# A change to a kernel

A Trainium2 kernel in raw Bass. Each change is traced through the code before it is run; then its result is given, and at the end why.

## The inputs

From the reference program:

~~~python
kernel_name = 'mk_seq_preln_d2_jaxref_r4_cd4da0'
~~~

The reference program's inputs, by name, type and shape:

~~~text
L0_attn_x: float32 [8, 1024, 256]
L0_attn_w_qkv: float32 [768, 256]
L0_attn_w_o: float32 [256, 256]
L0_attn_ln1_g: float32 [256]
L0_attn_ln1_b: float32 [256]
L0_attn_ln2_g: float32 [256]
L0_attn_ln2_b: float32 [256]
L0_attn_mlp_w1: float32 [1024, 256]
L0_attn_mlp_b1: float32 [1024]
L0_attn_mlp_w2: float32 [256, 1024]
L0_attn_mlp_b2: float32 [256]
L0_ffn_W_r: float32 [256, 256]
L0_ffn_W_k: float32 [256, 256]
L0_ffn_W_v: float32 [256, 256]
L0_ffn_mu_r: float32 [256]
L0_ffn_mu_k: float32 [256]
L1_attn_in_proj_w: float32 [1024, 256]
L1_attn_conv_w: float32 [512, 1, 4]
L1_attn_x_proj_w: float32 [96, 512]
L1_attn_dt_proj_w: float32 [512, 64]
L1_attn_dt_proj_b: float32 [512]
L1_attn_A_log: float32 [512, 16]
L1_attn_D: float32 [512]
L1_attn_out_proj_w: float32 [256, 512]
L1_ffn_Wr: float32 [256, 8]
L1_ffn_br: float32 [8]
L1_ffn_W1: float32 [8, 256, 1024]
L1_ffn_b1: float32 [8, 1024]
L1_ffn_W2: float32 [8, 1024, 256]
L1_ffn_b2: float32 [8, 256]
~~~

## The kernel

This version passes the check below. Parts that the changes do not touch are left out, as marked.

~~~python
from contextlib import ExitStack
import concourse.bass as bass
from concourse import mybir
ALU = mybir.AluOpType
ACT = mybir.ActivationFunctionType
AX = mybir.AxisListType
F32 = mybir.dt.float32
BF16 = mybir.dt.bfloat16
U32 = mybir.dt.uint32
P = 128
CREDIT = 4
class Sem:
    def __init__(self, nc, ctx, name, per=1, step=1):
        self.sem = ctx.enter_context(nc.semaphore(name))
        self.per, self.step = per, step
    def at(self, i, k=1):
        return self.sem, (CREDIT + i * self.per + k) * self.step
class Use:
    def __init__(self, bank, n, f):
        self.bank, self.n, self.f = bank, n, f
ATT, LAG, RING = 2.2, 2, 4
QUAD = 4
AHEAD, SUM_AT, GATE_AT = 4, 3, 4
TILES = 64
VECTOR_TILE = 3
STEPS = {
    "head": [3] * 4,
    "front": [4] + [1] * 4 + [1.5] * 2 + [ATT] * (32 + LAG + 1)
    + [3, 3, 3, 4, 4, 4, 3.5, 3.5, 3, 4, 10, 2, 2, 3, 3, 3, 3],
    "middle": [1.7] * 8 + [3.4] * 4 + [4] + [1] * 4 + [4, 4],
    "scan": [1.5] * (TILES + GATE_AT),
    "back": [3.5, 3.5, 3, 3, 3],
    "route": [10],
    "expert": ([1.7] * 8 + [7] * 2) * 2,
}
ATT0 = 7
AFTER = ATT0 + 32 + LAG + 1
def uses_of(stage, step):
    if stage == "front":
        if step == 0:
            return [("t1.0", 0), ("t1.1", 1)]
        if step < 5:
# ... lines 43 to 59 left out
            7: [("m1", 1)],
            10: [("t3.0", 0), ("t3.1", 1)],
            11: [("rk0", 2), ("rk1", 3)],
            12: [("rr0", 0), ("rr1", 1)],
            13: [("rv0", 2), ("rv1", 3)],
            16: [("t4.0", 0), ("t4.1", 1)],
        }.get(step - AFTER, [])
    if stage == "middle":
        if step < 4:
            return [(f"x{step}", (2, 3, 0, 1)[step])]
        if step < 8:
            return [(f"z{step - 4}", (6, 7, 2, 3)[step - 4])]
        if step < 12:
            return [(f"c{step - 8}", (0, 1, 6, 7)[step - 8])]
        if step == 12:
            return [("low", 2)]
        if step < 17:
            return [(f"dt{step - 13}", (3, 0, 1, 6)[step - 13])]
        return []
    if stage == "scan":
        out = [("c", 7), ("b", 7)] if step == 0 else []
        if step == 0:
            out += [("d0", 4), ("d1", 5)]
        elif step + 1 < TILES:
            out.append((f"d{step + 1}", 4 + (step + 1) % 2))
        if step >= 3 + SUM_AT and (step - 3 - SUM_AT) % 16 == 0 and step < TILES:
            out.append((f"y{(step - 3 - SUM_AT) // 16}", 6))
        return out
    if stage == "back":
# ... lines 89 to 95 left out
def weave(long, short, long_cost, short_cost):
    flat = [[(s, i, k) for s, i in run for k in range(len(STEPS[s]))] for run in (long, short)]
    order, spent, at = [], [0.0, 0.0], 0
    for s in flat[0]:
        order.append(s)
        spent[0] += STEPS[s[0]][s[2]]
        while at < len(flat[1]) and spent[1] / short_cost < spent[0] / long_cost:
            order.append(flat[1][at])
            spent[1] += STEPS[flat[1][at][0]][flat[1][at][2]]
            at += 1
    return order + flat[1][at:]
# ... lines 107 to 120 left out
def build_block_stack(nc, d):
    BATCH, SEQ, D = d["x"].shape
    KD = D // P
    GT = 4
    G = GT * P
    GROUPS = SEQ // G
    HEADS, HD = 16, 16
    WINDOW = 128
    FF = d["mlp_w1T"].shape[1]
    KF = FF // P
    ED = d["out_wT"].shape[0]
    KE = ED // P
    NS = d["A_log"].shape[1]
    RANK = d["dt_wT"].shape[0]
    TAPS = d["conv_w"].shape[1]
    EXPERTS, _, MFF = d["W1"].shape
    KM = MFF // P
    EPS = 1e-5
    MASKED = -1e30
    QSCALE = float(HD) ** -0.5
    PAIRS = HEADS // 2
    EL = P // NS
# ... lines 143 to 145 left out
    uses = {}
    for stage, i, step in order:
        for name, bank in uses_of(stage, step):
# ... lines 149 to 151 left out
    with ExitStack() as ctx:
        def sb(name, shape, dt=F32):
            return ctx.enter_context(nc.sbuf_tensor(name, shape, dt))
        banks = [ctx.enter_context(nc.psum_tensor(f"bank{i}", [P, 512], F32)) for i in range(8)]
        filled = [ctx.enter_context(nc.semaphore(f"filled{i}")) for i in range(8)]
        drained = [ctx.enter_context(nc.semaphore(f"drained{i}")) for i in range(8)]
        def free(u):
            return drained[u.bank], CREDIT + u.n
        def full(u):
            return filled[u.bank], CREDIT + u.f + 1
        def gone(u):
            return drained[u.bank], CREDIT + u.n + 1
# ... lines 164 to 166 left out
        w_2 = sb("w_2", [P, KF, D])
        w_r = sb("w_r", [P, KD, D])
        w_k = sb("w_k", [P, KD, D])
        w_v = sb("w_v", [P, KD, D])
        w_in = sb("w_in", [P, KD, 2 * ED])
        w_x = sb("w_x", [P, KE, RANK + 2 * NS])
        w_dt = sb("w_dt", [RANK, ED])
        w_out = sb("w_out", [P, KE, D])
        w_route = sb("w_route", [P, KD, EXPERTS])
        b_route = sb("b_route", [1, EXPERTS])
        vecs = sb("vecs", [P, 64])
        conv_w = sb("conv_w", [P, KE, TAPS])
        conv_diag = sb("conv_diag", [P, KE, TAPS, P])
        a_rep = sb("a_rep", [P, TILES])
        pick_b = sb("pick_b", [RANK + 2 * NS, 2, NS, EL])
        own_row = sb("own_row", [P, EL])
        sum_n = sb("sum_n", [P, 4, 32])
        b2_rows = sb("b2_rows", [P, D])
        ident = sb("ident", [P, P])
        band = sb("band", [P, 2, P])
        band_first = sb("band_first", [P, 2, P])
        ones_row = sb("ones_row", [1, P])
        power = sb("power", [P, GT])
        col = {}
        at_col = 0
# ... lines 192 to 211 left out
        TURNED = 6
        region_f = sb("region_f", [P, KF * G])
        q_own = region_f[:, 0:2048].rearrange("p (k a t) -> p k a t", k=KD, a=2)
        prob = region_f[:, 2048:4096].rearrange("p (r a k) -> p r a k", r=RING, a=2)
        hT = region_f[:, 0:KF * G].rearrange("p (f t) -> p f t", t=G)
        mixT = region_f[:, 0:4 * G].rearrange("p (a k t) -> p a k t", a=2, k=KD)
        diff = region_f[:, 4 * G:6 * G].rearrange("p (k t) -> p k t", k=KD)
        xp_tail = sb("xp_tail", [P, KE, TAPS - 1])
        zs = sb("zs", [P, KE, G])
        xc = sb("xc", [P, KE, G])
        dbc = sb("dbc", [RANK + 2 * NS, G])
        delta = sb("delta", [P, KE, G])
        u = sb("u", [P, KE, G])
        state = sb("state", [P, TILES])
        region_s = sb("region_s", [P, 8 * G])
        xpT = region_s[:, 0:KE * (TAPS - 1 + G)].rearrange("p (e t) -> p e t", e=KE)
        d_rows = sb("d_rows", [P, 6, G])
        D_RING, U_RING = 6, 12
        b_rows = sb("b_rows", [P, G])
        c_rows = sb("c_rows", [P, G])
        x3 = sb("x3", [P, GROUPS, GT, D])
        y4T = sb("y4T", [P, KD, SEQ])
        sums = sb("sums", [P, GROUPS, KD])
        mean = sb("mean", [P, KD])
        scores = sb("scores", [1, 8])
        top = sb("top", [1, 8])
        top_i = sb("top_i", [1, 8], U32)
        e_b1 = sb("e_b1", [P, KM])
        e_b2 = sb("e_b2", [1, D])
        delta_dram = nc.dram_tensor("delta_dram", (2, ED, G), F32, kind="Internal").ap()
        u_dram = nc.dram_tensor("u_dram", (2, ED, G), F32, kind="Internal").ap()
        s_w = ctx.enter_context(nc.semaphore("weights_landed"))
        s_pool = ctx.enter_context(nc.semaphore("gpsimd_constants"))
        s_diag = ctx.enter_context(nc.semaphore("conv_diag_built"))
        s_a = ctx.enter_context(nc.semaphore("a_log_landed"))
        s_act = ctx.enter_context(nc.semaphore("a_rep_built"))
        s_chain = ctx.enter_context(nc.semaphore("constants_step"))
        s_dve = ctx.enter_context(nc.semaphore("vector_constants"))
        sems = []
        def sem(name, per=1, step=1):
            s = Sem(nc, ctx, name, per, step)
            sems.append(s)
            return s
# ... lines 255 to 263 left out
            def __init__(self, name, per):
                self.stats = sb(f"stats_{name}", [P, GT, 6])
                self.mean_var = sb(f"mean_var_{name}", [P, GT, 2])
                self.rstd = sb(f"rstd_{name}", [P, GT])
                self.stat = sem(f"ln_stat_{name}", 2 * per)
                self.power = sem(f"ln_rstd_{name}", 2 * per)
                self.out = sem(f"ln_out_{name}", per)
        ln_h, ln_f, ln_b = Norm("head", 2), Norm("front", 3), Norm("back", 1)
        carry_in = sem("carry_in")
        prob_ready = sem("prob_ready", 32)
        values_done = sem("values_done", 8)
        rden_ready = sem("rden_ready", 4)
        rden_wide_ready = sem("rden_wide_ready", 4)
        aT_ready = sem("aT_ready", 4)
        base_sum = sem("base_sum")
        base_ready = sem("base_ready")
        front_zero = sem("front_zero")
        diff_ready = sem("diff_ready")
        mix_ready = sem("mix_ready", 4)
        k_sq = sem("k_sq", 2)
        x2_ready = sem("x2_ready", 2)
        xp_ready = sem("xp_ready")
        tail_ready = sem("tail_ready")
        sp_in = sem("sp_in", 4)
        sp_exp = sem("sp_exp")
        sp_ln = sem("sp_ln", 4)
        u_ready = sem("u_ready", 4)
        bc_ready = sem("bc_ready")
        bx_ready = sem("bx_ready", TILES - TILES // 4)
        bx_own = sem("bx_own", TILES // 4)
        hc_ready = sem("hc_ready", TILES)
        summed = sem("summed", TILES // 4)
        state_ready = sem("state_ready", TILES)
        yg_ready = sem("yg_ready", KE)
        mean_sum = sem("mean_sum")
# ... lines 299 to 303 left out
        def flat(ap):
            return ap.rearrange("p t c -> p (t c)")
        def tiles(t, n):
            return flat(t[:, 2 * n:2 * n + 2, :])
        def states_kept(i, k):
            return state_ready.sem, CREDIT + (i // 2) * TILES + (TILES if i % 2 else k)
        def landed(sems_of_slots, i, k):
            n = i * TILES + k
            s = sems_of_slots[n % len(sems_of_slots)]
            return s.sem, (CREDIT + n // len(sems_of_slots) + 1) * 16
        def rows_of(i, k):
            slot = (i * TILES + k) % U_RING
            return region_s[:, slot * G:(slot + 1) * G] if slot < 8 else u[:, slot - 8, :]
        def delta_of(i, k):
            return d_rows[:, (i * TILES + k) % D_RING, :]
        def place(k):
            m, j = divmod(k, 16)
            r, q = divmod(j, 4)
            return m, q, r
        def block_of(k):
            m, q, r = place(k)
            return 16 * m + 4 * q + r
        def bx_done(i, k):
            if k % 4 == VECTOR_TILE:
                return bx_own.at(i, k // 4 + 1)
            return bx_ready.at(i, k - k // 4 + 1)
        def turned(g, n):
            slot = n % TURNED
            if slot < 2:
                return probT[:, slot, :]
            if slot < 4:
                return x1[:, g, 2 * (slot - 2):2 * (slot - 2) + 2, :].rearrange("p t c -> p (t c)")
            return nT[:, slot - 4, 1:1 + G]
        def pe_transposes(e, src, u0, u1):
            for c, use in enumerate((u0, u1)):
                e.wait_ge(*free(use))
                for t in range(GT):
                    ins = e.transpose(banks[use.bank][:, t * P:(t + 1) * P], src[:, t, c * P:(c + 1) * P], ident[:, :])
                ins.then_inc(filled[use.bank], 1)
        def pe_product_T(e, use, lhsT, rhs, parts, rows=P):
            e.wait_ge(*free(use))
            for n in range(parts):
                ins = e.matmul(banks[use.bank][0:rows, :], lhsT(n), rhs(n), start=(n == 0), stop=(n == parts - 1))
            ins.then_inc(filled[use.bank], 1)
        def pe_product_rows(e, use, n, srcT, weight, parts, bias=None):
            e.wait_ge(*free(use))
            for j in range(2):
                t = 2 * n + j
                out = banks[use.bank][:, j * D:(j + 1) * D]
                for k in range(parts):
                    ins = e.matmul(out, srcT(k, slice(t * P, (t + 1) * P)), weight(k),
                                   start=(k == 0), stop=(k == parts - 1 and bias is None))
                if bias is not None:
                    ins = e.matmul(out, ones_row[:, :], bias, start=False, stop=True)
            ins.then_inc(filled[use.bank], 1)
        def pe_head(e, i):
            yield from range(4)
        def pe_front(e, i):
            g = i % GROUPS
            def use(name):
                return uses["front", i, name]
# ... lines 365 to 378 left out
            def turn(n):
                at = use(f"p{n}")
                e.wait_ge(*free(at))
                e.wait_ge(*prob_ready.at(i, n + 1))
                for par in range(2):
                    for half in range(2):
                        ins = e.transpose(banks[at.bank][:, (2 * par + half) * P:(2 * par + half + 1) * P],
                                          prob[:, n % RING, par, half * P:(half + 1) * P], ident[:, :])
                ins.then_inc(filled[at.bank], 1)
# ... lines 388 to 474 left out
        def pe_middle(e, i):
            def use(name):
                return uses["middle", i, name]
            e.wait_ge(*gone(uses["front", i, "t4.0"]))
            e.wait_ge(*gone(uses["front", i, "t4.1"]))
            for m in range(KE):
                pe_product_T(e, use(f"x{m}"), lambda n: w_in[:, n, m * P:(m + 1) * P], lambda n: nT[:, n, 1:1 + G], KD)
                yield
            for m in range(KE):
                pe_product_T(e, use(f"z{m}"), lambda n: w_in[:, n, ED + m * P:ED + (m + 1) * P],
                             lambda n: nT[:, n, 1:1 + G], KD)
                yield
            e.wait_ge(*xp_ready.at(i))
            for m in range(KE):
                e.wait_ge(*gone(use(f"x{m}")))
                pe_product_T(e, use(f"c{m}"), lambda n: conv_diag[:, m, n, :], lambda n: xpT[:, m, n:n + G], TAPS)
                yield
            for m in range(KE):
                e.wait_ge(*gone(use(f"c{m}")))
            pe_product_T(e, use("low"), lambda n: w_x[:, n, :], lambda n: xc[:, n, :], KE, rows=RANK + 2 * NS)
            yield
            e.wait_ge(*gone(use("low")))
            for m in range(KE):
                pe_product_T(e, use(f"dt{m}"), lambda n: w_dt[:, m * P:(m + 1) * P], lambda n: dbc[0:RANK, :], 1)
                yield
            yield
            yield
        def pe_scan(e, i):
            def use(name):
                return uses["scan", i, name]
            def rows_bc(name, j):
                at = use(name)
                e.wait_ge(*free(at))
                e.matmul(banks[at.bank][:, :], pick_b[:, j, :, :].rearrange("k n e -> k (n e)"), dbc[:, :],
                         start=True, stop=True).then_inc(filled[at.bank], 1)
            def sums(b):
                m, _, r = place(4 * b)
                at = use(f"y{m}")
                if r == 0:
                    e.wait_ge(*free(at))
                e.wait_ge(*hc_ready.at(i, 4 * b + 4))
                for q in range(4):
                    ins = e.matmul(banks[at.bank][32 * q:32 * q + 32, :], sum_n[:, r, :], rows_of(i, 4 * b + q),
                                   start=(r == 0), stop=(r == 3), skip_group_check=True)
                ins.then_inc(summed.sem, 1)
            e.wait_ge(*gone(uses["middle", i, "low"]))
            rows_bc("c", 1)
            rows_bc("b", 0)
# ... lines 523 to 526 left out
        def pe_back(e, i):
            def use(name):
                return uses["back", i, name]
            e.wait_ge(*yg_ready.at(i, KE))
            for n in range(GT // 2):
                pe_product_rows(e, use(f"w{n}"), n, lambda k, t: delta[:, k, t], lambda k: w_out[:, k, :], KE)
                yield
            yield
            yield
            e.wait_ge(*ln_b.out.at(i, 1))
            pe_transposes(e, z, use("t5.0"), use("t5.1"))
            yield
        def pe_route(e, b):
            at = uses["route", b, "pick"]
            e.wait_ge(*mean_ready.at(b))
            e.wait_ge(*free(at))
            for k in range(KD):
                e.matmul(banks[at.bank][0:1, 0:EXPERTS], mean[:, k:k + 1], w_route[:, k, :], start=(k == 0), stop=False)
            e.matmul(banks[at.bank][0:1, 0:EXPERTS], ones_row[:, 0:1], b_route[:, :],
                     start=False, stop=True).then_inc(filled[at.bank], 1)
            yield
        def pe_expert(e, b):
            e.wait_ge(*w_picked.at(b, 4))
            for g in range(GROUPS):
# ... lines 551 to 558 left out
                for n in range(GT // 2):
                    pe_product_rows(e, uses["expert", b, f"e{g}.{KM + n}"], n, lambda k, t: hT[:, k, t],
                                    lambda k: w_2[:, k, :], KM, bias=e_b2[:, :])
                    yield
        def act_transposed(e, pair, out, func=ACT.Copy, scale=None, bias=None):
            for c, use in enumerate(pair):
                e.wait_ge(*full(use))
                if bias is None:
                    ins = e.activation(out(c), banks[use.bank][:, :], func)
                else:
                    ins = e.activation(out(c), banks[use.bank][:, :], func, bias=bias[:, c:c + 1], scale=scale[:, c:c + 1])
                ins.then_inc(drained[use.bank], 1)
        def act_head(e, i):
            yield from range(4)
        def act_front(e, i):
            g = i % GROUPS
            def use(name):
                return uses["front", i, name]
            def norm_T(c):
                return nT[:, c, 1:1 + G]
# ... lines 579 to 593 left out
            for n in range(32 + LAG + 1):
                if n > LAG and (n - LAG - 1) % PAIRS == PAIRS - 1:
# ... lines 596 to 600 left out
                    e.activation(ao[:, c % 2, :, :, :], banks[at.bank][:, :].rearrange("p (a k t) -> p a k t", a=2, k=KD),
                                 ACT.Copy).then_inc(drained[at.bank], 1)
                if LAG <= n < 32 + LAG:
                    at = use(f"p{n - LAG}")
                    e.wait_ge(*full(at))
                    if n - LAG >= TURNED:
                        e.wait_ge(*values_done.at(i, (n - LAG - TURNED) // QUAD + 1))
                    e.activation(turned(g, n - LAG), banks[at.bank][:, :], ACT.Copy).then_inc(drained[at.bank], 1)
                if n < 32:
                    c, p = divmod(n, PAIRS)
# ... lines 611 to 642 left out
            for n in range(GT // 2):
                at = use(f"rr{n}")
                e.wait_ge(*full(at))
                e.activation(tiles(z, n), banks[at.bank][:, :], ACT.Tanh, scale=0.5).then_inc(drained[at.bank], 1)
            yield
            yield
            yield
            yield
            act_transposed(e, (use("t4.0"), use("t4.1")), norm_T)
            yield
        def act_middle(e, i):
            def use(name):
                return uses["middle", i, name]
            yield from range(4)
            if i:
                e.wait_ge(*yg_ready.at(i - 1, KE))
            for m in range(KE):
                at = use(f"z{m}")
                e.wait_ge(*full(at))
                e.activation(zs[:, m, :], banks[at.bank][:, :], ACT.Silu).then_inc(drained[at.bank], 1)
                yield
            for m in range(KE):
                at = use(f"c{m}")
                e.wait_ge(*full(at))
                e.activation(xc[:, m, :], banks[at.bank][:, :], ACT.Silu).then_inc(drained[at.bank], 1)
                yield
            at = use("low")
            e.wait_ge(*full(at))
            e.activation(dbc[:, :], banks[at.bank][0:RANK + 2 * NS, :], ACT.Copy).then_inc(drained[at.bank], 1)
            yield
            yield from range(3)
            e.wait_ge(*sp_in.at(i, 4))
            e.activation(delta[:, :, :], delta[:, :, :], ACT.Exp).then_inc(sp_exp.sem, 1)
            e.wait_ge(*sp_exp.at(i))
            for m in range(KE):
                e.activation(delta[:, m, :], delta[:, m, :], ACT.Ln, bias=1.0).then_inc(sp_ln.sem, 1)
            yield
            yield
            yield
        def act_scan(e, i):
            def use(name):
                return uses["scan", i, name]
            def decays(k):
                at = use(f"d{k}")
                e.wait_ge(*landed(d_landed, i, k))
                e.wait_ge(*free(at))
                j = block_of(k)
                e.activation(banks[at.bank][:, :], delta_of(i, k), ACT.Exp,
                             scale=a_rep[:, j:j + 1]).then_inc(filled[at.bank], 1)
            def keep_state(k):
                if i % 2 == 0:
                    e.wait_ge(*gone(use(f"d{k}")))
                    e.activation(state[:, k:k + 1], rows_of(i, k)[:, G - 1:G], ACT.Copy).then_inc(state_ready.sem, 1)
            if i == 0:
                e.wait_ge(s_a, 16 * NS)
                e.activation(a_rep[:, :], a_rep[:, :], ACT.Exp).then_inc(s_act, 1)
                e.wait_ge(s_act, 1)
                e.activation(a_rep[:, :], a_rep[:, :], ACT.Copy, scale=-1.0).then_inc(s_act, 1)
                e.wait_ge(s_act, 2)
            for name, rows in (("c", c_rows), ("b", b_rows)):
# ... lines 703 to 706 left out
                ins = e.activation(rows[:, :], banks[at.bank][:, :], ACT.Copy)
                ins.then_inc(drained[at.bank] if name == "c" else bc_ready.sem, 1)
            decays(0)
            decays(1)
# ... lines 711 to 716 left out
        def act_back(e, i):
            g = i % GROUPS
            yield from range(4)
            if i > 1:
                e.wait_ge(*mean_sum.at(i // 2 - 1))
            for c in range(KD):
                at = uses["back", i, f"t5.{c}"]
                e.wait_ge(*full(at))
                e.activation(y4T[:, c, g * G:(g + 1) * G], banks[at.bank][:, :], ACT.Copy,
                             accum_out=sums[:, g, c:c + 1]).then_inc(drained[at.bank], 1)
            yield
        def act_route(e, b):
            yield
        def act_expert(e, b):
            e.wait_ge(*w_picked.at(b, 4))
            for g in range(GROUPS):
                for m in range(KM):
                    at = uses["expert", b, f"e{g}.{m}"]
                    e.wait_ge(*full(at))
                    e.activation(hT[:, m, :], banks[at.bank][:, :], ACT.Relu,
                                 bias=e_b1[:, m:m + 1]).then_inc(drained[at.bank], 1)
                    yield
                yield
                yield
        def dve_stats(e, ln, i, k, src):
            for t in range(GT):
                ins = e.bn_stats(ln.stats[:, t, :], src[:, t, :])
            ins.then_inc(ln.stat.sem, 1)
            e.wait_ge(*ln.stat.at(i, 2 * k + 1))
            for t in range(GT):
                ins = e.bn_aggr(ln.mean_var[:, t, :], ln.stats[:, t, :])
            ins.then_inc(ln.stat.sem, 1)
        def dve_apply(e, ln, i, k, src, dst):
            e.wait_ge(*ln.power.at(i, 2 * k + 2))
            for t in range(GT):
                ins = e.tensor_scalar(dst[:, t, :], src[:, t, :], ln.mean_var[:, t, 0:1], ln.rstd[:, t:t + 1],
                                      ALU.subtract, ALU.mult)
            ins.then_inc(ln.out.sem, 1)
# ... lines 755 to 771 left out
        def dve_front(e, i):
            g = i % GROUPS
            def use(name):
                return uses["front", i, name]
# ... lines 776 to 815 left out
            for n in range(GT // 2):
                at = use(f"o{n}")
                e.wait_ge(*full(at))
                e.tensor_tensor(tiles(y, n), banks[at.bank][:, :], tiles(y, n), ALU.add).then_inc(drained[at.bank], 1)
            yield
            e.wait_ge(*gone(use("o0")))
# ... lines 822 to 830 left out
            for n in range(GT // 2):
# ... lines 832 to 834 left out
                xs = tiles(x1[:, g, :, :], n)
                e.tensor_tensor(xs, banks[at.bank][:, :], xs, ALU.add).then_inc(drained[at.bank], 1)
                yield
            e.wait_ge(*gone(use("m0")))
# ... lines 839 to 851 left out
            for a, mu in ((1, "mu_k"), (0, "mu_r")):
                for k in range(KD):
                    e.scalar_tensor_tensor(out=mixT[:, a, k, :], in0=diff[:, k, :], scalar=col[mu][:, k:k + 1],
                                           in1=nT[:, k, 0:G], op0=ALU.mult, op1=ALU.add).then_inc(mix_ready.sem, 1)
            yield
            yield
            yield
            for n in range(GT // 2):
# ... lines 860 to 862 left out
                e.scalar_tensor_tensor(out=tiles(z, n), in0=tiles(z, n), scalar=1.0, in1=banks[at.bank][:, :],
                                       op0=ALU.add, op1=ALU.mult).then_inc(drained[at.bank], 1)
            for n in range(GT // 2):
                xs = tiles(x1[:, g, :, :], n)
                e.wait_ge(*gone(use(f"rv{n}")))
                e.scalar_tensor_tensor(out=xs, in0=tiles(z, n), scalar=0.5, in1=xs,
                                       op0=ALU.mult, op1=ALU.add).then_inc(x2_ready.sem, 1)
            yield
            e.wait_ge(*x2_ready.at(i, 2))
            dve_stats(e, ln_f, i, 2, x1[:, g, :, :])
            yield
            dve_apply(e, ln_f, i, 2, x1[:, g, :, :], z)
            yield
            yield
        def dve_middle(e, i):
            g = i % GROUPS
            def use(name):
                return uses["middle", i, name]
            if i:
                e.wait_ge(*summed.at(i - 1, TILES // 4))
            if g == 0:
                ins = e.memset(xpT[:, :, 0:TAPS - 1], 0.0)
            else:
                e.wait_ge(*tail_ready.at(i // 2))
                ins = e.tensor_copy(xpT[:, :, 0:TAPS - 1], xp_tail[:, :, :])
            ins.then_inc(xp_ready.sem, 1)
            for m in range(KE):
                at = use(f"x{m}")
                e.wait_ge(*full(at))
                e.tensor_copy(xpT[:, m, TAPS - 1:TAPS - 1 + G], banks[at.bank][:, :]).then_inc(drained[at.bank], 1)
                yield
            yield from range(9)
            for m in range(KE):
                at = use(f"dt{m}")
                e.wait_ge(*full(at))
                if i:
                    e.wait_ge(*full(uses["back", i - 1, "w1"]))
                e.tensor_scalar(delta[:, m, :], banks[at.bank][:, :], col["dt_b"][:, m:m + 1], 40.0,
                                ALU.add, ALU.min).then_inc(sp_in.sem, 1)
                yield
            yield
            for m in range(KE):
                at = use(f"dt{m}")
                e.wait_ge(*sp_ln.at(i, m + 1))
                e.scalar_tensor_tensor(out=delta[:, m, :], in0=banks[at.bank][:, :], scalar=col["dt_b"][:, m:m + 1],
                                       in1=delta[:, m, :], op0=ALU.add, op1=ALU.max).then_inc(drained[at.bank], 1)
            for m in range(KE):
                e.wait_ge(*gone(use(f"dt{m}")))
                e.tensor_tensor(u[:, m, :], delta[:, m, :], xc[:, m, :], ALU.mult).then_inc(u_ready.sem, 1)
            yield
        def dve_scan(e, i):
            def use(name):
                return uses["scan", i, name]
            def times_b(k):
                at, rows = use("b"), rows_of(i, k)
                e.wait_ge(*full(at))
                e.wait_ge(*landed(u_landed, i, k))
                ins = e.tensor_tensor(rows, rows, banks[at.bank][:, :], ALU.mult)
                ins.then_inc(bx_own.sem, 1)
                if k + 4 >= TILES:
                    e.wait_ge(*bx_own.at(i, TILES // 4))
                    e.wait_ge(*bc_ready.at(i))
                    e.sem_inc(drained[at.bank], 1)
            def run_h(k):
                at, rows = use(f"d{k}"), rows_of(i, k)
                e.wait_ge(*full(at))
                e.wait_ge(*bx_done(i, k))
                if i % 2:
                    e.wait_ge(*states_kept(i - 1, k + 1))
                e.tensor_tensor_scan(rows, banks[at.bank][:, :], rows, state[:, k:k + 1] if i % 2 else 0.0,
                                     ALU.mult, ALU.add).then_inc(drained[at.bank], 1)
            def gate(m):
                at = use(f"y{m}")
                e.wait_ge(*summed.at(i, 4 * m + 4))
                e.scalar_tensor_tensor(out=xc[:, m, :], in0=xc[:, m, :], scalar=col["D"][:, m:m + 1],
                                       in1=banks[at.bank][:, :], op0=ALU.mult, op1=ALU.add).then_inc(drained[at.bank], 1)
                e.wait_ge(*gone(at))
                e.wait_ge(*d_stored[m].at(i))
                e.tensor_tensor(delta[:, m, :], xc[:, m, :], zs[:, m, :], ALU.mult).then_inc(yg_ready.sem, 1)
            for k in range(len(STEPS["scan"])):
                if k + 1 < TILES and (k + 1) % 4 == VECTOR_TILE:
# ... lines 944 to 949 left out
        def dve_back(e, i):
# ... lines 951 to 953 left out
            for n in range(GT // 2):
                at = uses["back", i, f"w{n}"]
                e.wait_ge(*full(at))
                e.tensor_tensor(tiles(x3[:, g, :, :], n), banks[at.bank][:, :], tiles(x1[:, g, :, :], n),
                                ALU.add).then_inc(drained[at.bank], 1)
                yield
            e.wait_ge(*gone(uses["back", i, "w0"]))
# ... lines 961 to 967 left out
        def dve_route(e, b):
            at = uses["route", b, "pick"]
            for g in range(GROUPS):
                for c in range(KD):
                    e.wait_ge(*gone(uses["back", 2 * b + g, f"t5.{c}"]))
            e.tensor_tensor(mean[:, :], sums[:, 0, :], sums[:, 1, :], ALU.add).then_inc(mean_sum.sem, 1)
            e.wait_ge(*mean_sum.at(b))
            e.tensor_scalar(mean[:, :], mean[:, :], 1.0 / SEQ, None, ALU.mult).then_inc(mean_ready.sem, 1)
# ... lines 976 to 984 left out
        def dve_expert(e, b):
            for g in range(GROUPS):
                yield from range(KM)
                for n in range(GT // 2):
                    at = uses["expert", b, f"e{g}.{KM + n}"]
                    xs = tiles(x3[:, g, :, :], n)
                    e.wait_ge(*full(at))
                    e.tensor_tensor(xs, banks[at.bank][:, :], xs, ALU.add).then_inc(drained[at.bank], 1)
                    yield
        def pool_rstd(e, ln, i, k):
            e.wait_ge(*ln.stat.at(i, 2 * k + 2))
            e.wait_ge(*ln.out.at(i, k))
            e.tensor_scalar(ln.rstd[:, :], ln.mean_var[:, :, 1], EPS, None, ALU.add).then_inc(ln.power.sem, 1)
            e.wait_ge(*ln.power.at(i, 2 * k + 1))
            e.tensor_tensor(ln.rstd[:, :], ln.rstd[:, :], power[:, :], ALU.pow).then_inc(ln.power.sem, 1)
        def pool_head(e, i):
            pool_rstd(e, ln_h, i, 0)
            yield
            yield
            pool_rstd(e, ln_h, i, 1)
            yield
            yield
        def pool_front(e, i):
            g = i % GROUPS
            def use(name):
                return uses["front", i, name]
# ... lines 1011 to 1019 left out
            for n in range(32 + LAG + 1):
                if n > LAG and (n - LAG - 1) % PAIRS == PAIRS - 1:
                    c = (n - LAG - 1) // PAIRS
                    e.wait_ge(*gone(use(f"a{c}")))
                    e.tensor_tensor(aT[:, :, c * P:(c + 1) * P], ao[:, c % 2, 0, :, :], ao[:, c % 2, 1, :, :],
                                    ALU.mult).then_inc(aT_ready.sem, 1)
                if n and n % PAIRS == 0 and n <= 32:
                    c = n // PAIRS - 1
# ... lines 1028 to 1036 left out
            yield
            e.tensor_tensor(x1[:, g, :, :], x_in[:, :, :], y[:, :, :], ALU.add).then_inc(base_sum.sem, 1)
            e.wait_ge(*base_sum.at(i))
            e.tensor_tensor(x1[:, g, :, :], x1[:, g, :, :],
                            b2_rows[:, :].rearrange("p (o c) -> p o c", o=1).broadcast_to([P, GT, D]),
                            ALU.add).then_inc(base_ready.sem, 1)
            yield from range(6)
            pool_rstd(e, ln_f, i, 1)
# ... lines 1045 to 1050 left out
            for m in range(KD):
                e.wait_ge(*gone(use(f"rk{m}")))
                e.tensor_tensor(aT[:, m, :], aT[:, m, :], aT[:, m, :], ALU.mult).then_inc(k_sq.sem, 1)
            yield
            yield
            yield
            pool_rstd(e, ln_f, i, 2)
            yield
            yield
            yield
        def pool_middle(e, i):
            yield from range(11)
            if i % 2 == 0:
                for m in range(KE):
                    e.wait_ge(*gone(uses["middle", i, f"x{m}"]))
                e.tensor_copy(xp_tail[:, :, :], xpT[:, :, G:G + TAPS - 1]).then_inc(tail_ready.sem, 1)
            yield from range(8)
        def pool_scan(e, i):
            def times_b(k):
                if k % 4 != VECTOR_TILE:
                    rows = rows_of(i, k)
                    e.wait_ge(*landed(u_landed, i, k))
                    e.tensor_tensor(rows, rows, b_rows[:, :], ALU.mult).then_inc(bx_ready.sem, 1)
            def times_c(k):
                rows = rows_of(i, k)
                e.wait_ge(*gone(uses["scan", i, f"d{k}"]))
                if i % 2 == 0:
                    e.wait_ge(*states_kept(i, k + 1))
                e.tensor_tensor(rows, rows, c_rows[:, :], ALU.mult).then_inc(hc_ready.sem, 1)
            e.wait_ge(*bc_ready.at(i))
            times_b(0)
            times_b(1)
            for k in range(len(STEPS["scan"])):
                if k + 2 < TILES:
                    times_b(k + 2)
                if 0 < k <= TILES:
                    times_c(k - 1)
                yield
        def pool_back(e, i):
            yield
            yield
            pool_rstd(e, ln_b, i, 0)
            yield
            yield
            yield
        def pool_route(e, b):
            yield
        def pool_expert(e, b):
            yield from range(20)
        def sp_head(e, i):
            yield from range(4)
        def sp_front(e, i):
            yield from range(AFTER + 2)
            if i + 1 < 2 * BATCH:
                e.wait_ge(*base_sum.at(i))
                e.dma_start(x_in[:, :, :], x_view[i + 1]).then_inc(x_landed.sem, 16)
            yield from range(15)
        def sp_middle(e, i):
            yield from range(18)
            for m in range(KE):
                e.wait_ge(*gone(uses["middle", i, f"dt{m}"]))
                e.dma_start(delta_dram[i % 2, m * P:(m + 1) * P, :], delta[:, m, :]).then_inc(d_stored[m].sem, 16)
            for m in range(KE):
                e.wait_ge(*u_ready.at(i, m + 1))
                e.dma_start(u_dram[i % 2, m * P:(m + 1) * P, :], u[:, m, :]).then_inc(u_stored[m].sem, 16)
            yield
        def sp_scan(e, i):
            def load(k):
                m, rows = place(k)[0], slice(EL * block_of(k), EL * block_of(k) + EL)
                if k % 16 == 0:
                    e.wait_ge(*d_stored[m].at(i))
                if k >= D_RING:
                    e.wait_ge(*full(uses["scan", i, f"d{k - D_RING}"]))
                e.dma_start(delta_of(i, k), delta_dram[i % 2, rows, :].rearrange(
                    "(o e) t -> o e t", o=1).broadcast_to([NS, EL, G])).then_inc(
                        d_landed[(i * TILES + k) % D_RING].sem, 16)
                if k == 0:
                    for n in range(KE):
                        e.wait_ge(*u_stored[n].at(i))
                    if i % 2 == 0:
                        e.wait_ge(*tail_ready.at(i // 2))
                if k >= U_RING:
                    e.wait_ge(*summed.at(i, (k - U_RING) // 4 + 1))
                e.dma_start(rows_of(i, k), u_dram[i % 2, rows, :].rearrange(
                    "(o e) t -> o e t", o=1).broadcast_to([NS, EL, G])).then_inc(
                        u_landed[(i * TILES + k) % U_RING].sem, 16)
            for k in range(AHEAD):
                load(k)
            for k in range(len(STEPS["scan"])):
                if k + AHEAD < TILES:
                    load(k + AHEAD)
                yield
        def sp_back(e, i):
            yield from range(5)
# ... lines 1145 to 1157 left out
        def sp_expert(e, b):
            for g in range(GROUPS):
                yield from range(KM + 1)
                for n in range(GT // 2):
                    e.wait_ge(*gone(uses["expert", b, f"e{g}.{KM + n}"]))
                e.dma_start(out_view[2 * b + g], x3[:, g, :, :]).then_inc(out_stored.sem, 16)
                if g and b < BATCH - 1:
                    for dst, src in MLP_WEIGHTS:
                        e.dma_start(dst, src).then_inc(w_back.sem, 16)
                yield
        MLP_WEIGHTS = (
# ... lines 1169 to 1171 left out
        WEIGHTS = (
# ... lines 1173 to 1185 left out
        ) + MLP_WEIGHTS + tuple((col[n], d[n]) for n in (
            "ln1_g", "ln1_b", "ln2_g", "ln2_b", "mlp_b1", "mu_r", "mu_k", "dt_b", "D"))
        def run(e, head, front, middle, scan, back, route, expert):
            stages = {"head": head, "front": front, "middle": middle, "scan": scan, "back": back,
                      "route": route, "expert": expert}
            begun = {}
            for stage, i, step in order:
                if (stage, i) not in begun:
                    begun[stage, i] = stages[stage](e, i)
                next(begun[stage, i])
            for (stage, i), rest in begun.items():
                assert next(rest, "end") == "end", (stage, i)
        def constants(e):
            e.wait_ge(s_w, 16 * len(WEIGHTS))
            e.wait_ge(s_pool, 1)
            e.wait_ge(s_dve, 3)
            e.wait_ge(s_diag, 3)
# ... lines 1203 to 1220 left out
        def _(e):
            e.memset(ident[:, :], 0.0).then_inc(s_chain, 1)
            e.memset(band[:, :, :], 0.0).then_inc(s_chain, 1)
            e.memset(v_pad[:, :, :, :, :], 0.0)
# ... lines 1225 to 1241 left out
        def _(e):
            e.memset(col["own"], 0.0).then_inc(s_dve, 1)
            e.memset(scores[:, :], 0.0)
            e.wait_ge(s_dve, 1)
            for q in range(4):
                e.memset(col["own"][32 * q:32 * q + 16, 0:1], QSCALE)
                ins = e.memset(col["own"][32 * q:32 * q + 32, 1:2], QSCALE)
            ins.then_inc(s_dve, 1)
            e.wait_ge(s_dve, 2)
            for q in range(4):
                ins = e.memset(col["own"][32 * q:32 * q + 16, 1:2], 0.0)
            ins.then_inc(s_dve, 1)
            e.wait_ge(s_w, 16 * len(WEIGHTS))
            e.wait_ge(s_pool, 1)
            for m in range(KE):
                for k in range(TAPS):
                    ins = e.tensor_scalar(conv_diag[:, m, k, :], ident[:, :], conv_w[:, m, k:k + 1], None, ALU.mult)
            for j in range(2):
                at = RANK + j * NS
                e.tensor_copy(pick_b[:, j, :, :], ident[0:RANK + 2 * NS, at:at + NS].rearrange(
                    "k (n o) -> k n o", o=1).broadcast_to([RANK + 2 * NS, NS, EL]))
            e.memset(sum_n[:, :, :], 0.0).then_inc(s_diag, 1)
            e.tensor_reduce(own_row[:, :], ident[:, :].rearrange("p (n e) -> p e n", e=EL), AX.X, ALU.add).then_inc(s_diag, 1)
            e.wait_ge(s_diag, 2)
            for r in range(4):
                ins = e.tensor_copy(sum_n[:, r, EL * r:EL * r + EL], own_row[:, :])
            ins.then_inc(s_diag, 1)
            constants(e)
            run(e, dve_head, dve_front, dve_middle, dve_scan, dve_back, dve_route, dve_expert)
        @block.scalar
        def _(e):
            constants(e)
            run(e, act_head, act_front, act_middle, act_scan, act_back, act_route, act_expert)
        @block.tensor
        def _(e):
            constants(e)
            run(e, pe_head, pe_front, pe_middle, pe_scan, pe_back, pe_route, pe_expert)
def kernel(**inputs):
# ... lines 1280 to 1283 left out
    def columns(v):
        return np.ascontiguousarray(v.reshape(-1, P).T)
    def transposed(v):
        return np.ascontiguousarray(v.T)
# ... lines 1288 to 1308 left out
    d = {n: nc.dram_tensor(f"in_{n}", v.shape, mybir.dt.from_np(v.dtype), kind="ExternalInput").ap()
         for n, v in arrays.items()}
    x = arrays["x"]
    d["out"] = nc.dram_tensor("out_y", x.shape, mybir.dt.from_np(x.dtype), kind="ExternalOutput").ap()
# ... lines 1313 to 1316 left out
~~~

## The check

Each version is built for the chip and then run in the instruction-level simulator with its race detector on. The run must end, and the outputs must be finite and agree with the reference within bounds. A version can fail by a data race, a semaphore race, a deadlock, NaN or inf, wrong values, a read of memory that it has not written, or a refusal by the build. The simulator fills memory that was never written with NaN and refuses most reads of bytes that still belong to an earlier tile.

## Change 1, to the kernel above

~~~diff
--- before.py
+++ after.py
@@ -27,7 +27,7 @@
     "head": [3] * 4,
     "front": [4] + [1] * 4 + [1.5] * 2 + [ATT] * (32 + LAG + 1)
     + [3, 3, 3, 4, 4, 4, 3.5, 3.5, 3, 4, 10, 2, 2, 3, 3, 3, 3],
-    "middle": [1.7] * 8 + [3.4] * 4 + [4] + [1] * 4 + [4, 4],
+    "middle": [3] * 4 + [1.7] * 4 + [1] * 4 + [4] + [1] * 4 + [4, 4],
     "scan": [1.5] * (TILES + GATE_AT),
     "back": [3.5, 3.5, 3, 3, 3],
     "route": [10],
@@ -69,11 +69,9 @@
             return [(f"x{step}", (2, 3, 0, 1)[step])]
         if step < 8:
             return [(f"z{step - 4}", (6, 7, 2, 3)[step - 4])]
-        if step < 12:
-            return [(f"c{step - 8}", (0, 1, 6, 7)[step - 8])]
         if step == 12:
             return [("low", 2)]
-        if step < 17:
+        if 12 < step < 17:
             return [(f"dt{step - 13}", (3, 0, 1, 6)[step - 13])]
         return []
     if stage == "scan":
@@ -176,7 +174,6 @@
         b_route = sb("b_route", [1, EXPERTS])
         vecs = sb("vecs", [P, 64])
         conv_w = sb("conv_w", [P, KE, TAPS])
-        conv_diag = sb("conv_diag", [P, KE, TAPS, P])
         a_rep = sb("a_rep", [P, TILES])
         pick_b = sb("pick_b", [RANK + 2 * NS, 2, NS, EL])
         own_row = sb("own_row", [P, EL])
@@ -224,7 +221,6 @@
         u = sb("u", [P, KE, G])
         state = sb("state", [P, TILES])
         region_s = sb("region_s", [P, 8 * G])
-        xpT = region_s[:, 0:KE * (TAPS - 1 + G)].rearrange("p (e t) -> p e t", e=KE)
         d_rows = sb("d_rows", [P, 6, G])
         D_RING, U_RING = 6, 12
         b_rows = sb("b_rows", [P, G])
@@ -282,8 +278,10 @@
         mix_ready = sem("mix_ready", 4)
         k_sq = sem("k_sq", 2)
         x2_ready = sem("x2_ready", 2)
-        xp_ready = sem("xp_ready")
-        tail_ready = sem("tail_ready")
+        taps = sem("taps", 3 * KE)
+        edge = sem("edge", 3 * KE)
+        xc_ready = sem("xc_ready", KE)
+        tail_ready = sem("tail_ready", KE)
         sp_in = sem("sp_in", 4)
         sp_exp = sem("sp_exp")
         sp_ln = sem("sp_ln", 4)
@@ -484,13 +482,9 @@
                 pe_product_T(e, use(f"z{m}"), lambda n: w_in[:, n, ED + m * P:ED + (m + 1) * P],
                              lambda n: nT[:, n, 1:1 + G], KD)
                 yield
-            e.wait_ge(*xp_ready.at(i))
+            yield from range(4)
             for m in range(KE):
-                e.wait_ge(*gone(use(f"x{m}")))
-                pe_product_T(e, use(f"c{m}"), lambda n: conv_diag[:, m, n, :], lambda n: xpT[:, m, n:n + G], TAPS)
-                yield
-            for m in range(KE):
-                e.wait_ge(*gone(use(f"c{m}")))
+                e.wait_ge(*xc_ready.at(i, m + 1))
             pe_product_T(e, use("low"), lambda n: w_x[:, n, :], lambda n: xc[:, n, :], KE, rows=RANK + 2 * NS)
             yield
             e.wait_ge(*gone(use("low")))
@@ -653,18 +647,24 @@
         def act_middle(e, i):
             def use(name):
                 return uses["middle", i, name]
-            yield from range(4)
             if i:
                 e.wait_ge(*yg_ready.at(i - 1, KE))
             for m in range(KE):
+                at = use(f"x{m}")
+                e.wait_ge(*full(at))
+                e.activation(xc[:, m, :], banks[at.bank][:, :], ACT.Copy,
+                             scale=conv_w[:, m, TAPS - 1:TAPS]).then_inc(taps.sem, 1)
+                yield
+            for m in range(KE):
                 at = use(f"z{m}")
                 e.wait_ge(*full(at))
                 e.activation(zs[:, m, :], banks[at.bank][:, :], ACT.Silu).then_inc(drained[at.bank], 1)
                 yield
             for m in range(KE):
-                at = use(f"c{m}")
-                e.wait_ge(*full(at))
-                e.activation(xc[:, m, :], banks[at.bank][:, :], ACT.Silu).then_inc(drained[at.bank], 1)
+                e.wait_ge(*gone(use(f"x{m}")))
+                if i % 2:
+                    e.wait_ge(*edge.at(i // 2, 3 * m + 3))
+                e.activation(xc[:, m, :], xc[:, m, :], ACT.Silu).then_inc(xc_ready.sem, 1)
                 yield
             at = use("low")
             e.wait_ge(*full(at))
@@ -880,16 +880,27 @@
                 return uses["middle", i, name]
             if i:
                 e.wait_ge(*summed.at(i - 1, TILES // 4))
-            if g == 0:
-                ins = e.memset(xpT[:, :, 0:TAPS - 1], 0.0)
-            else:
-                e.wait_ge(*tail_ready.at(i // 2))
-                ins = e.tensor_copy(xpT[:, :, 0:TAPS - 1], xp_tail[:, :, :])
-            ins.then_inc(xp_ready.sem, 1)
             for m in range(KE):
                 at = use(f"x{m}")
                 e.wait_ge(*full(at))
-                e.tensor_copy(xpT[:, m, TAPS - 1:TAPS - 1 + G], banks[at.bank][:, :]).then_inc(drained[at.bank], 1)
+                e.wait_ge(*taps.at(i, 3 * m + 1))
+                if g == 0:
+                    e.tensor_copy(xp_tail[:, m, :], banks[at.bank][:, G - TAPS + 1:G]).then_inc(tail_ready.sem, 1)
+                else:
+                    e.wait_ge(*tail_ready.at(i // 2, KE))
+                for n in range(1, TAPS):
+                    tap = conv_w[:, m, TAPS - 1 - n:TAPS - n]
+                    if g:
+                        e.scalar_tensor_tensor(out=xc[:, m, 0:n], in0=xp_tail[:, m, TAPS - 1 - n:TAPS - 1], scalar=tap,
+                                               in1=xc[:, m, 0:n], op0=ALU.mult, op1=ALU.add).then_inc(edge.sem, 1)
+                    ins = e.scalar_tensor_tensor(out=xc[:, m, n:G], in0=banks[at.bank][:, 0:G - n], scalar=tap,
+                                                 in1=xc[:, m, n:G], op0=ALU.mult, op1=ALU.add)
+                    if n < TAPS - 1:
+                        ins.then_inc(taps.sem, 1)
+                        e.wait_ge(*taps.at(i, 3 * m + n + 1))
+                        if g:
+                            e.wait_ge(*edge.at(i // 2, 3 * m + n))
+                ins.then_inc(drained[at.bank], 1)
                 yield
             yield from range(9)
             for m in range(KE):
@@ -1060,10 +1071,6 @@
             yield
         def pool_middle(e, i):
             yield from range(11)
-            if i % 2 == 0:
-                for m in range(KE):
-                    e.wait_ge(*gone(uses["middle", i, f"x{m}"]))
-                e.tensor_copy(xp_tail[:, :, :], xpT[:, :, G:G + TAPS - 1]).then_inc(tail_ready.sem, 1)
             yield from range(8)
         def pool_scan(e, i):
             def times_b(k):
@@ -1127,8 +1134,6 @@
                 if k == 0:
                     for n in range(KE):
                         e.wait_ge(*u_stored[n].at(i))
-                    if i % 2 == 0:
-                        e.wait_ge(*tail_ready.at(i // 2))
                 if k >= U_RING:
                     e.wait_ge(*summed.at(i, (k - U_RING) // 4 + 1))
                 e.dma_start(rows_of(i, k), u_dram[i % 2, rows, :].rearrange(
@@ -1253,9 +1258,6 @@
             ins.then_inc(s_dve, 1)
             e.wait_ge(s_w, 16 * len(WEIGHTS))
             e.wait_ge(s_pool, 1)
-            for m in range(KE):
-                for k in range(TAPS):
-                    ins = e.tensor_scalar(conv_diag[:, m, k, :], ident[:, :], conv_w[:, m, k:k + 1], None, ALU.mult)
             for j in range(2):
                 at = RANK + j * NS
                 e.tensor_copy(pick_b[:, j, :, :], ident[0:RANK + 2 * NS, at:at + NS].rearrange(
~~~

### Trace

1. The diff, hunk by hunk.
 - STEPS "middle": 4 + 4 + 4 + 1 + 4 + 2 = 19 entries before and after, with new costs.
 - `uses_of`: the `c{m}` uses (banks 0, 1, 6, 7) go. `low` (bank 2) and `dt` keep their steps.
 - `conv_diag` and `xpT` go.
 - Semaphores: `xp_ready` goes. `taps` (12 a round), `edge` (12 per odd round) and `xc_ready` (4) come. `tail_ready` has period 4.
 - `pe_middle`: the four convolution products go, and `low` waits on `xc_ready`.
 - `act_middle`: a scaled Copy of bank `x{m}` into `xc[:, m]` increments `taps`. A later in-place Silu increments `xc_ready`. The `yg_ready` wait moves up.
 - `dve_middle`: writes `xp_tail`, adds three taps into `xc`, increments `taps`, `edge` and `drained`.
 - `pool_middle`: the tail copy goes. `sp_scan`: the `tail_ready` wait goes.
 - Setup: the `conv_diag` fill goes.

2. Step counts. `pe_middle` yields 4 + 4 + 4 + 1 + 4 + 2 = 19. `act_middle` yields 4 + 4 + 4 + 1 + 3 + 3 = 19. `dve_middle` yields 4 + 9 + 4 + 1 + 1 = 19. `pool_middle` yields 11 + 8 = 19. The assert in `run` is met.

3. Setup. Does `e.wait_ge(s_diag, 3)` still get three increments? The memset of `sum_n`, the reduce and the last copy give them. The removed loop carried no increment, and the `s_w` and `s_pool` waits stay. `conv_w` is a loaded weight that `constants` waits for through `s_w`, so its bytes exist before the first scale reads them.

4. Operands. The Copy reads PSUM and writes SBUF with a `[P, 1]` scale. The Trainium skill's ScalarE page says an ACTIVATE takes scale as an immediate or a per-partition pointer. Each new `scalar_tensor_tensor` has at most one PSUM tensor input, `banks[at.bank][:, 0:G - n]`, with `xc` in SBUF. Both are within the rules.

5. Tail columns. With G = 512 and TAPS = T, the even round copies bank columns G-T+1..G-1 to `xp_tail`. The `3 * KE` period fits T = 4, giving columns 509, 510, 511. For n = 1 the edge reads tail column 2 for output 0. For n = 3 it reads 0..2 for outputs 0..2. The tap index is 3-n, and Copy used tap 3. This matches the old `xpT[:, m, n:n + G]` convolution.

6. Does the next even round overwrite `xp_tail` while an edge still reads it? ACT waits `edge.at(i // 2, 3 * m + 3)` before Silu in the odd round. DVE's next tail write waits on an ACT `taps` increment that follows that Silu. Ordered.

7. Reuse of `xc` and `region_s`. Copy into `xc` follows `yg_ready.at(i - 1, KE)`, after the gates that read `xc`. The first loads of a new scan follow `u_stored`, which follows `u_ready`, which follows DVE's `summed.at(i - 1, TILES // 4)`. The dropped `tail_ready` wait guarded only `xpT`, which no longer exists.

8. Does the moved `yg_ready` wait make a cycle? DVE already waits for all of round i-1's `summed` at step 0 of the same stage. The gates come from scan i-1 on DVE. The schedule lines are left out, so its exact place is not shown; no printed line makes a cycle.

9. `taps`, with i = 0 and the credit of 4 subtracted. ACT increments once per m: `scale=conv_w[:, m, TAPS - 1:TAPS]).then_inc(taps.sem, 1)`. DVE increments after n = 1 and n = 2: `ins.then_inc(taps.sem, 1)`. DVE waits 3m+1 before its first tap, then 3m+n+1 after n.
 - m = 0: ACT's first Copy brings 1, and DVE's wait for 1 passes. DVE issues n = 1, then waits for 2. Intended: Copy m = 0 plus DVE n = 1.
 - Can ACT reach Copy m = 1 first? Its only wait there is `full(x1)`, bank 3, filled by a PE product that waits `free(x1)` on that bank. Nothing on ACT waits for DVE's tap n = 1. So Copy m = 1 can itself supply the second increment.

10. A middle case. For m = 1 the first wait is 4. DVE's own earlier increments are at most 2, so ACT must have given two: this wait does protect the Copy. The next waits, 5 and 6, can be met with ACT's m = 2 and m = 3 in place of DVE's own n = 1 and n = 2. For m = 3 the waits 10, 11, 12 have all four ACT increments in already, so they are exact. The opening waits hold throughout; the inner waits for m = 0, 1 and 2 do not.

11. Consequence. When the wait for 2 passes on Copy m = 1, DVE issues n = 2, reading `xc[:, 0, 2:G]` that n = 1 may still be writing. The VectorE page says its DRAIN does not make a same-engine read-after-write safe. So a data hazard follows from the ambiguous wait. The ambiguity itself is in place on every schedule: increments from two unordered engines can satisfy the same threshold.

12. `edge`: only DVE increments it, with waits 3m+n in order, so no other engine can satisfy them. The edge n = 3 is issued before the tap that increments `drained`, so that increment covers it, and ACT's wait of 3m+3 covers it too. `xc_ready` is incremented by ACT alone and `tail_ready` by DVE alone.

13. Bank use. PE refills an `x` bank only after DVE's last tap increments `drained`. DVE's opening wait places that after ACT's Copy read. No bank conflict arises from these lines.

14. Weighing. Arithmetic, space, step counts and buffer reuse hold. The fault is `taps` shared by ACT and DVE: the wait for 3m+n+1 can be met with a later Copy's increment instead of the tap's. The overlapping in-place accumulation is its consequence and may be reported instead. The forecast is a semaphore race, first met at round 0, m = 0, n = 1.

Verdict before the run: it fails with a semaphore race (chance of passing: 6 in 100).

### Result

The version failed with a semaphore race.

~~~text
SemaphoreRace: Activation (I-20535) increments semaphore 175:taps from 7 to 8 and is not ordered after DVE (I-10111)'s wait for it >= 6, which can be met by DVE (I-10109) (incremented it to 6) and also by this update: on hardware the wait may pass after either.
~~~

## Trying a fix

Step 9 found this. DVE's wait for 6 is CREDIT plus 2, at m = 0, n = 1; I-10109 is that tap, and Activation's I-20535 is the unordered Copy for m = 1. Copies and taps need separate counters, so no Copy can stand in for a tap.

~~~diff
--- before.py
+++ after.py
@@ -279,5 +279,6 @@
         k_sq = sem("k_sq", 2)
         x2_ready = sem("x2_ready", 2)
-        taps = sem("taps", 3 * KE)
+        tap_base = sem("tap_base", KE)
+        taps = sem("taps", 2 * KE)
         edge = sem("edge", 3 * KE)
         xc_ready = sem("xc_ready", KE)
@@ -654,5 +655,5 @@
                 e.wait_ge(*full(at))
                 e.activation(xc[:, m, :], banks[at.bank][:, :], ACT.Copy,
-                             scale=conv_w[:, m, TAPS - 1:TAPS]).then_inc(taps.sem, 1)
+                             scale=conv_w[:, m, TAPS - 1:TAPS]).then_inc(tap_base.sem, 1)
                 yield
             for m in range(KE):
@@ -884,5 +885,5 @@
                 at = use(f"x{m}")
                 e.wait_ge(*full(at))
-                e.wait_ge(*taps.at(i, 3 * m + 1))
+                e.wait_ge(*tap_base.at(i, m + 1))
                 if g == 0:
                     e.tensor_copy(xp_tail[:, m, :], banks[at.bank][:, G - TAPS + 1:G]).then_inc(tail_ready.sem, 1)
@@ -898,5 +899,5 @@
                     if n < TAPS - 1:
                         ins.then_inc(taps.sem, 1)
-                        e.wait_ge(*taps.at(i, 3 * m + n + 1))
+                        e.wait_ge(*taps.at(i, 2 * m + n))
                         if g:
                             e.wait_ge(*edge.at(i // 2, 3 * m + n))
~~~

Only ACT increments `tap_base`, four times a round, and only DVE increments `taps`, eight times a round. The waits at m + 1 and 2 * m + n match those counts exactly. One more semaphore is taken, which likely fits. The edge overlaps remain covered by the `taps` and `edge` waits. A hidden fault could still appear in the moved `yg_ready` wait or the left-out schedule, but the printed lines show none. Chance of passing: 88 in 100.

The patched version passed the check.

The run confirms that splitting the counter removes the report; the patched version was not run on a chip. It cures the fault and keeps the change whole, at the price of one more semaphore, which the build accepted. "I-20535 is the unordered Copy for m = 1" is likely, not stated: the message gives only Activation's step from 7 to 8. No run tested the hunks separately, and no other printed place needs the same repair.

## Why change 1 failed

With increments of 1, as here, a wait for at least a count that its engine does not yet know reached is safe from an increment it did not count only if that increment is ordered after the wait, or after the increments that the wait counted. The message applies this rule, and a Copy running ahead meets neither condition.

Before the change the convolution had no such ambiguous count. For each m the four taps were one accumulating PE product in PSUM, released by `xp_ready` and the drains of the `x` banks, and in the middle stage `xc[:, m]` was written once, by the Silu.

A chip could be harmed (not run): after an early pass, n = 2 may read `xc` while n = 1 still writes it. The Trainium skill's VectorE page says that the DRAIN does not make a same-engine read-after-write safe.

The trace in hindsight. Steps 9 and 10 decided it, and they hold. The opening waits 1, 4, 7 and 10 each force ACT's own Copy, because DVE's earlier increments are at most 0, 2, 4 and 6. Step 11's overlap is the consequence and was not reported as a separate fault. Step 3 rests partly on the left-out `WEIGHTS` lines for `conv_w`, and step 8 on the left-out schedule; the patched version keeps both and passed, which settles those doubts for the check.

To carry over. When a change lets two engines increment one semaphore, check for each threshold whether the other engine can run ahead and supply the missing count; opening waits may be exact while the inner ones are not.
